# A change to a kernel

A Trainium2 kernel in Tile. Each change is traced through the code before it is run; then its result is given, and at the end why.

## The inputs

From the reference program:

~~~python
kernel_name = 'mk_conv_attn_hybrid_d2_conv_nchw256_99c4c0'
~~~

The reference program's inputs, by name, type and shape:

~~~text
x: float32 [2, 256, 48, 48]
L0_conv_Wq: float32 [256, 256]
L0_conv_bq: float32 [256]
L0_conv_Wk: float32 [256, 256]
L0_conv_bk: float32 [256]
L0_conv_Wv: float32 [256, 256]
L0_conv_bv: float32 [256]
L0_conv_Wp: float32 [64, 2]
L0_conv_bp: float32 [64]
L0_conv_Wfc: float32 [2304, 256]
L0_conv_w1: float32 [256, 1, 3, 3]
L0_conv_w2: float32 [256, 1, 3, 3]
L0_conv_rate1: float32 []
L0_conv_rate2: float32 []
L1_attn_W_in: float32 [1160, 256]
L1_attn_conv_w: float32 [640, 4]
L1_attn_conv_b: float32 [640]
L1_attn_dt_bias: float32 [8]
L1_attn_A_log: float32 [8]
L1_attn_Dp: float32 [8]
L1_attn_gnorm_w: float32 [512]
L1_attn_norm_w: float32 [256]
L1_attn_W_out: float32 [256, 512]
L1_ffn_Wg: float32 [256, 8]
L1_ffn_bg: float32 [8]
L1_ffn_W1: float32 [8, 256, 1024]
L1_ffn_b1: float32 [8, 1024]
L1_ffn_W2: float32 [8, 1024, 256]
L1_ffn_b2: float32 [8, 256]
~~~

## The kernel

This version passes the check below. Parts that the changes do not touch are left out, as marked.

~~~python
from contextlib import ExitStack
import numpy as np
import concourse.bass as bass
import concourse.tile as tile
from concourse import mybir
from concourse._compat import with_exitstack
F32 = mybir.dt.float32
AF = mybir.ActivationFunctionType
ALU = mybir.AluOpType
AX = mybir.AxisListType
P = 128
B, C, H, W = 2, 256, 48, 48
N = H * W
NH = C // P
HD = 64
PAD = 3
HP = H + 2 * PAD
QR, QC = 8, 16
KR, KC = QR + 2 * PAD, QC + 2 * PAD
NKEY = KR * KC
KCH = ((0, 5), (5, 5), (10, 4))
NRB, NCB = H // QR, W // QC
NATT = 3
NEG = -3.0e38
DI, DS, SH = 512, 64, 8
CONV = DI + 2 * DS
NM = CONV // P
DPROJ = 2 * DI + 2 * DS + SH
NJ = 3
TB = NJ * P
NBLK = N // TB
E, HID = 8, 1024
NHC = HID // P
F32_EPS = float(np.finfo(np.float32).eps)
_VEC = {}
_n = 0
for _name, _k in (
    ("bq", NH), ("bk", NH), ("bp", 1), ("w1", NH * 9), ("w2", NH * 9), ("norm_w", NH),
    ("gnorm_w", DI // P), ("conv_w", NM * 4), ("conv_b", NM), ("b1", E * NHC),
):
    _VEC[_name] = (_n, _n + _k)
    _n += _k
NVEC = _n
_ROW = {}
_n = 0
for _name, _k in (
    ("bv", C), ("dt_bias", SH), ("A_log", SH), ("Dp", SH), ("bg", E), ("rate1", 1), ("rate2", 1),
):
    _ROW[_name] = (_n, _n + _k)
    _n += _k
NROW = _n
_CST = {}
_n = 0
for _name, _k in (
    ("ident", P), ("le", P), ("gt", P), ("group", P), ("amask", NKEY), ("rank", E),
):
    _CST[_name] = (_n, _n + _k)
    _n += _k
NCST = _n
def bcast(ap, axis, shape):
    return ap.unsqueeze(axis).to_broadcast(shape)
def together(*streams):
    streams = list(streams)
    while streams:
        for s in list(streams):
            if next(s, StopIteration) is StopIteration:
                streams.remove(s)
        yield
def interleave(*streams):
    for _ in together(*streams):
        pass
class Kernel:
    def __init__(self, ctx, tc, ins, out):
        self.ctx, self.tc, self.nc = ctx, tc, tc.nc
        self.ins, self.out = ins, out
    def pool(self, name, bufs, ctx=None, **kw):
        return (ctx or self.ctx).enter_context(self.tc.tile_pool(name=name, bufs=bufs, **kw))
    def bank(self):
        return self.ps.tile([P, 512], F32, tag="bank", name="bank")
    def banks(self):
        return self.ps2.tile([P, 2, 512], F32, tag="banks", name="banks")
    def setup(self):
        nc, ins = self.nc, self.ins
        self.ps = self.pool("ps", 4, space=bass.MemoryType.PSUM)
        self.ps2 = self.pool("ps2", 2, space=bass.MemoryType.PSUM)
        self.const = const = self.pool("const", 1)
        self.small = self.pool("small", 4)
        cst = const.tile([P, NCST], F32, name="cst")
        nc.sync.dma_start(cst, ins["cst"])
        vec = const.tile([P, NVEC], F32, name="vec")
        nc.sync.dma_start(vec, ins["vec"])
        row = const.tile([P, NROW], F32, name="row")
        nc.sync.dma_start(row, ins["row"].to_broadcast([P, NROW]))
        self.c = {k: cst[:, a:b] for k, (a, b) in _CST.items()}
        self.v = {k: vec[:, a:b] for k, (a, b) in _VEC.items()}
        self.r = {k: row[:, a:b] for k, (a, b) in _ROW.items()}
        self.ident = self.c["ident"]
        self.half = const.tile([P, 8], F32, name="half")
        nc.vector.memset(self.half, -0.5)
        self.ones = const.tile([P, DS], F32, name="ones")
        nc.vector.memset(self.ones, 1.0)
    def rsqrt(self, out, in_, eps, scale=1.0):
        nc = self.nc
        k = in_.shape[-1]
        t = self.small.tile([P, k], F32, tag=f"rs{k}", name="rs")
        nc.vector.tensor_scalar(t, in_, scale, eps, ALU.mult, ALU.add)
        nc.gpsimd.tensor_tensor(out, t, self.half[:, :k], ALU.pow)
    def layer0(self, ctx):
        nc, ins, v, r = self.nc, self.ins, self.v, self.r
        wts = self.pool("l0w", 1, ctx)
        self.xpp = self.pool("xpp", 1, ctx)
        self.att = self.pool("att", NATT, ctx)
        w = {}
        for k in ("Wq", "Wk", "Wv"):
            w[k] = wts.tile([P, NH, C], F32, name=k)
            nc.scalar.dma_start(w[k], ins[k].rearrange("(h p) o -> p h o", p=P))
        wp = wts.tile([2, P], F32, name="wp")
        nc.scalar.dma_start(wp, ins["Wp"])
        pos = self.xpp.tile([2, HP, HP], F32, tag="kp0", name="pos")
        nc.scalar.dma_start(pos, ins["pos"].rearrange("a (r c) -> a r c", r=HP))
        bq8 = wts.tile([P, NH], F32, name="bq8")
        nc.vector.tensor_scalar(bq8, v["bq"], HD ** -0.5, None, ALU.mult)
        bkp = wts.tile([P, NH], F32, name="bkp")
        nc.vector.tensor_scalar(bkp, v["bk"], v["bp"], None, ALU.add)
        w2r = wts.tile([P, NH * 9], F32, name="w2r")
        nc.vector.tensor_scalar(w2r, v["w2"], r["rate2"], None, ALU.mult)
        pe = wts.tile([P, HP, HP], F32, name="pe")
        for g in range(6):
            ps = self.bank()
            nc.tensor.matmul(ps[:, : 9 * HP], lhsT=wp, rhs=pos[:, 9 * g : 9 * g + 9, :], start=True, stop=True)
            nc.scalar.copy(pe[:, 9 * g : 9 * g + 9, :], ps[:, : 9 * HP].rearrange("p (r c) -> p r c", r=9))
        self.l0 = dict(w, bq8=bq8, bkp=bkp, w2r=w2r, pe=pe)
        for b in range(B):
            self.layer0_image(b)
            if b == 0:
                self.scale_weights()
    def group_norm(self, b, h):
        nc = self.nc
        x = self.x[b][:, h, :]
        st = self.small.tile([P, 6, 6], F32, tag="gst", name="gst")
        for i in range(6):
            nc.vector.bn_stats(st[:, i, :], x[:, i * 384 : (i + 1) * 384])
        mv = self.small.tile([P, 2], F32, tag="gmv", name="gmv")
        nc.vector.bn_aggr(mv, st)
        ps = self.bank()
        nc.tensor.matmul(ps[:, 0:1], lhsT=self.c["group"], rhs=mv[:, 0:1], start=True, stop=True)
        mean = self.small.tile([P, 1], F32, tag="gmean", name="gmean")
        nc.vector.tensor_copy(mean, ps[:, 0:1])
        d = self.small.tile([P, 1], F32, tag="gd", name="gd")
        nc.vector.tensor_sub(d, mv[:, 0:1], mean)
        vd = self.small.tile([P, 1], F32, tag="gvd", name="gvd")
        nc.vector.scalar_tensor_tensor(vd, d, d, mv[:, 1:2], ALU.mult, ALU.add)
        ps = self.bank()
        nc.tensor.matmul(ps[:, 0:1], lhsT=self.c["group"], rhs=vd, start=True, stop=True)
        rstd = self.small.tile([P, 1], F32, tag="grstd", name="grstd")
        self.rsqrt(rstd, ps[:, 0:1], 1e-5)
        xp = self.xpp.tile([P, HP, HP], F32, tag=f"xp{h}", name=f"xp{h}")
# ... lines 158 to 170 left out
    def conv_steps(self, b, xp):
        nc = self.nc
        def taps(o, i, w, off, first):
            for k in sorted(range(9), key=lambda k: k != 4):
                di, dj = k // 3 - 1, k % 3 - 1
                r0, r1 = max(0, -di), min(H, H - di)
                c0, c1 = max(0, -dj), min(W, W - dj)
                src = i[:, off + r0 + di : off + r1 + di, off + c0 + dj : off + c1 + dj]
                dst = o[:, r0:r1, c0:c1]
                if first and k == 4:
                    nc.vector.tensor_scalar(dst, src, w[:, k : k + 1], None, ALU.mult)
                else:
                    nc.vector.scalar_tensor_tensor(dst, src, w[:, k : k + 1], dst, ALU.mult, ALU.add)
                if k not in (0, 4):
                    yield
        for h in range(NH):
            cols = slice(9 * h, 9 * h + 9)
            hid = self.att.tile([P, H, W], F32, tag="hid", name="hid", bufs=1)
            yield from taps(hid, xp[h], self.v["w1"][:, cols], PAD, True)
# ... lines 190 to 192 left out
    def layer0_image(self, b):
        nc, l0 = self.nc, self.l0
        xp = [self.group_norm(b, h) for h in range(NH)]
        q, kp = [], []
        for h in range(NH):
            qh = self.xpp.tile([P, NRB, NCB, QR * QC], F32, tag=f"q{h}", name=f"q{h}")
# ... lines 199 to 213 left out
            kh = self.xpp.tile([P, HP, HP], F32, tag=f"kp{h}", name=f"kp{h}")
# ... lines 215 to 227 left out
        def blocks(first):
            for i in range(first, NRB * NCB, NATT):
                yield from self.attend(b, i // NCB, i % NCB, xp, q, kp)
        interleave(*[blocks(i) for i in range(NATT)], self.conv_steps(b, xp))
    def attend(self, b, rb, cb, xp, q, kp):
        nc, l0, att = self.nc, self.l0, self.att
        r0, c0 = rb * QR, cb * QC
        win = att.tile([P, NH, NKEY], F32, tag="win", name="win")
# ... lines 236 to 239 left out
        val = att.tile([P, len(KCH), C], F32, tag="val", name="val")
# ... lines 241 to 249 left out
        prob = att.tile([P, 4, NKEY], F32, tag="prob", name="prob")
        top = self.small.tile([P, 4], F32, tag="top", name="top")
# ... lines 252 to 265 left out
        ntop = self.small.tile([P, 4], F32, tag="ntop", name="ntop")
        nc.vector.tensor_scalar(ntop, top, -1.0, None, ALU.mult)
        den = self.small.tile([P, 4], F32, tag="den", name="den")
# ... lines 269 to 272 left out
        rden = self.small.tile([P, 4], F32, tag="rden", name="rden")
# ... lines 274 to 278 left out
        for h in range(NH):
            pt = att.tile([P, 2, len(KCH), P], F32, tag="pt", name="pt")
# ... lines 281 to 287 left out
            nc.scalar.copy(
                pt[:full, :, :2, :].rearrange("p j i q -> p j (i q)"), ps[:full, :, : 2 * P],
            )
            nc.scalar.copy(pt[:last, :, 2, :], ps[:last, :, 2 * P : 3 * P])
            yield
            po = self.bank()
            for j in range(2):
                a = 2 * h + j
                for i, (kr, nr) in enumerate(KCH):
                    nk = nr * KC
                    nc.tensor.matmul(
                        po[j * HD : (j + 1) * HD, :P], lhsT=val[:nk, i, a * HD : (a + 1) * HD], rhs=pt[:nk, j, i, :],
                        start=i == 0, stop=i == len(KCH) - 1,
                    )
            x = self.x[b][:, h, :].rearrange("p (r c) -> p r c", r=H)[:, r0 : r0 + QR, c0 : c0 + QC]
            nc.vector.tensor_tensor(x, po[:, :P].rearrange("p (r c) -> p r c", r=QR), x, ALU.add)
    def mamba(self, ctx):
        self.m = self.pool("m", 2, ctx)
        self.state, self.halo = {}, {}
        interleave(*[self.mamba_image(b) for b in range(B)])
    def mamba_weights(self):
        nc, ins, r = self.nc, self.ins, self.r
        wts = self.pool("l1w", 1)
        win = wts.tile([P, NH, DPROJ], F32, name="win")
        nc.sync.dma_start(win, ins["W_in"].rearrange("(h p) o -> p h o", p=P))
        wout = wts.tile([P, DI // P, C], F32, name="wout")
        nc.sync.dma_start(wout, ins["W_out"].rearrange("(h p) o -> p h o", p=P))
        wg = wts.tile([P, NH, E], F32, name="wg")
        nc.sync.dma_start(wg, ins["Wg"].rearrange("(h p) o -> p h o", p=P))
        b2 = wts.tile([E, C], F32, name="b2")
        nc.sync.dma_start(b2, ins["b2"])
        na = wts.tile([P, SH], F32, name="na")
        nc.scalar.activation(na, r["A_log"], AF.Exp)
        nc.vector.tensor_scalar(na, na, -1.0, None, ALU.mult)
        self.l1 = dict(win=win, wout=wout, wg=wg, b2=b2, na=na)
    def scale_weights(self):
        nc, l1, v = self.nc, self.l1, self.v
        for name, norm, n in (("win", "norm_w", NH), ("wout", "gnorm_w", DI // P)):
            for k in range(n):
                w = l1[name][:, k, :]
                nc.gpsimd.tensor_scalar(w, w, v[norm][:, k : k + 1], None, ALU.mult)
    def transposes(self, out, pieces, engine=None):
        nc = self.nc
        ps = self.bank()
        n = 0
        for piece in pieces:
            k = piece.shape[0]
            nc.tensor.transpose(ps[: piece.shape[-1], n : n + k], piece, self.ident[:k, :k])
            n += k
        (engine or nc.scalar.copy)(out, ps[:, :n])
    def halves(self, ap):
        return ap.rearrange("p (k q) -> p k q", k=NH)
    def residual(self, g, j):
        b, blk = divmod(g, NBLK)
        return self.x[b][:, :, blk * TB + j * P : blk * TB + (j + 1) * P]
    def layer_norm(self, t, eps):
        nc, small, nj = self.nc, self.small, len(t)
        st = small.tile([P, nj, 6], F32, tag=f"lst{nj}", name="lst")
        mv = small.tile([P, nj, 2], F32, tag=f"lmv{nj}", name="lmv")
        for j in range(nj):
            nc.vector.bn_stats(st[:, j, :], t[j])
            nc.vector.bn_aggr(mv[:, j, :], st[:, j, :])
        rstd = small.tile([P, nj], F32, tag=f"lrs{nj}", name="lrs")
        self.rsqrt(rstd, mv[:, :, 1], eps)
        return mv, rstd
    def project(self, ps, lhs, rhs):
        for k in range(NH):
            self.nc.tensor.matmul(ps, lhsT=lhs(k), rhs=rhs(k), start=k == 0, stop=k == NH - 1)
    def mamba_image(self, b):
        tail = iter(())
        for blk in range(NBLK):
            block = {}
            yield from together(self.mamba_front(b, blk, block), tail)
            tail = iter(())
            for j in range(NJ):
                yield from together(self.scan_chunk(b, blk, j, block), tail)
                tail = self.mamba_tail(b * NBLK + blk, j, block)
        yield from tail
    def mamba_front(self, b, blk, block):
        nc, l1, small = self.nc, self.l1, self.small
        t0 = blk * TB
        win = l1["win"]
        t = self.m.tile([P, NJ, C], F32, tag="al", name="t")
# ... lines 371 to 374 left out
        ms = small.tile([P, NJ], F32, tag="ms", name="ms")
        nc.vector.tensor_mul(ms, rs, rs)
        nc.vector.tensor_mul(ms, ms, mv[:, :, 1])
        rr = small.tile([P, NJ], F32, tag="rr", name="rr")
        self.rsqrt(rr, ms, F32_EPS)
        u = self.m.tile([P, NJ, C], F32, tag="mt", name="u")
# ... lines 381 to 391 left out
        xn = self.m.tile([P, NH, TB], F32, tag="xn", name="xn")
# ... lines 393 to 395 left out
        raw = self.m.tile([P, NM, TB + 3], F32, tag="raw", name="raw")
# ... lines 397 to 404 left out
        self.halo[b] = small.tile([P, NM, 3], F32, tag=f"halo{b}", name="halo", bufs=2)
        nc.vector.tensor_copy(self.halo[b], raw[:, :, TB : TB + 3])
        yield
        xc = self.m.tile([P, NM, TB], F32, tag="xc", name="xc")
# ... lines 409 to 419 left out
        ct = self.m.tile([DS, TB], F32, tag="ct", name="ct")
        nc.sync.dma_start(ct, xc[DS:P, NM - 1, :])
        z = self.m.tile([P, NJ, DI], F32, tag="z", name="z")
# ... lines 423 to 429 left out
        dt = small.tile([P, NJ, SH], F32, tag="dt", name="dt")
        nc.vector.tensor_tensor(
            dt, pd[:, : NJ * SH].rearrange("p (j s) -> p j s", j=NJ), bcast(self.r["dt_bias"], 1, [P, NJ, SH]), ALU.add
        )
        self.softplus(dt)
        a = small.tile([P, NJ, SH], F32, tag="a", name="a")
        nc.vector.tensor_tensor(a, dt, bcast(l1["na"], 1, [P, NJ, SH]), ALU.mult)
        lg = small.tile([P, NJ, E], F32, tag="lg", name="lg")
        block.update(xc=xc, bt=bt, ct=ct, z=z, dt=dt, a=a, lg=lg)
    def mamba_tail(self, g, j, block):
        nc, l1, small, lg, y = self.nc, self.l1, self.small, block["lg"], block["y", j]
        sq = self.m.tile([P, DI], F32, tag="yi", name="sq")
        ss = small.tile([P, 1], F32, tag="ss", name="ss")
        nc.scalar.activation(sq, y, AF.Square, accum_out=ss)
        rg = small.tile([P, 1], F32, tag="rg", name="rg")
        self.rsqrt(rg, ss, 1e-5, 1.0 / DI)
        yield
        yt = self.m.tile([P, DI // P, P], F32, tag="yt", name="yt")
        self.transposes(
            yt.rearrange("p k q -> p (k q)"), [y[:, k * P : (k + 1) * P] for k in range(DI // P)]
        )
        yield
        ps = self.bank()
        for k in range(DI // P):
            nc.tensor.matmul(
                ps[:, :C], lhsT=yt[:, k, :], rhs=l1["wout"][:, k, :], start=k == 0, stop=k == DI // P - 1
            )
        hj = self.residual(g, j)
        nc.vector.scalar_tensor_tensor(hj, self.halves(ps[:, :C]), rg, hj, ALU.mult, ALU.add)
        mv2, rs2 = self.layer_norm([hj], 1e-5)
        u2 = self.m.tile([P, C], F32, tag="yt", name="u2")
        nc.vector.tensor_scalar(self.halves(u2), hj, mv2[:, 0, 0:1], rs2, ALU.subtract, ALU.mult)
        yield
        u2t = self.u2t[g][:, :, j * P : (j + 1) * P]
        ps = self.bank()
        for k in range(NH):
            nc.tensor.transpose(ps[:, k * P : (k + 1) * P], u2[:, k * P : (k + 1) * P], self.ident)
        nc.scalar.copy(u2t, ps[:, :C].rearrange("p (k q) -> p k q", k=NH))
        yield
        ps = self.bank()
        self.project(ps[:, :E], lambda k: u2t[:, k, :], lambda k: l1["wg"][:, k, :])
        nc.vector.tensor_tensor(lg[:, j, :], ps[:, :E], self.r["bg"], ALU.add)
        if j == NJ - 1:
            self.gate(g, lg)
    def softplus(self, x):
        nc, small = self.nc, self.small
        e, w, c = (small.tile([P, NJ, SH], F32, tag=f"sp{k}", name=f"sp{k}") for k in range(3))
        nc.vector.tensor_scalar(e, x, -1.0, None, ALU.mult)
        nc.vector.tensor_tensor(e, e, x, ALU.min)
        nc.scalar.activation(e, e, AF.Exp)
        nc.vector.tensor_scalar(w, e, 1.0, None, ALU.add)
        nc.vector.tensor_scalar(c, w, -1.0, None, ALU.add)
        nc.vector.tensor_sub(c, e, c)
        nc.vector.reciprocal(e, w)
        nc.vector.tensor_mul(c, c, e)
        nc.scalar.activation(w, w, AF.Ln)
        nc.vector.tensor_add(w, w, c)
        nc.vector.scalar_tensor_tensor(x, x, 0.0, w, ALU.max, ALU.add)
    def scan_chunk(self, b, blk, j, block):
        xc, bt, ct, dt, a = (block[k] for k in ("xc", "bt", "ct", "dt", "a"))
        first = blk == 0 and j == 0
        nc, small, le, gt = self.nc, self.small, self.c["le"], self.c["gt"]
        cols = slice(j * P, (j + 1) * P)
        aj, dtj = a[:, j, :], dt[:, j, :]
        hp = lambda ap: ap.rearrange("p (s q) -> p s q", s=SH)
        al = self.m.tile([P, SH, P], F32, tag="al", name="al")
        nc.gpsimd.tensor_tensor(al, bcast(le, 1, [P, SH, P]), bcast(aj, 2, [P, SH, P]), ALU.mult)
        pg = self.bank()
        nc.tensor.matmul(pg[:, 0:P], lhsT=bt[:, cols], rhs=ct[:, cols], start=True, stop=True)
        nc.tensor.matmul(pg[:, P : P + SH], lhsT=le, rhs=aj, start=True, stop=True)
        nc.tensor.matmul(pg[:, P + SH : P + 2 * SH], lhsT=gt, rhs=aj, start=True, stop=True)
        nc.tensor.matmul(pg[:DS, P + 2 * SH : P + 3 * SH], lhsT=self.ones, rhs=aj, start=True, stop=True)
        nc.tensor.transpose(pg[:, 256 : 256 + DS], bt[:, cols], self.ident[:DS, :DS])
        gm = self.m.tile([P, P], F32, tag="gm", name="gm")
        nc.vector.tensor_tensor(gm, pg[:, 0:P], le, ALU.mult)
        ex = small.tile([P, 2 * SH], F32, tag="ex", name="ex")
        nc.scalar.activation(ex, pg[:, P : P + 2 * SH], AF.Exp)
        et = small.tile([DS, SH], F32, tag="et", name="et")
        nc.scalar.activation(et, pg[:DS, P + 2 * SH : P + 3 * SH], AF.Exp)
        btt = self.m.tile([P, DS], F32, tag="btt", name="btt")
        nc.scalar.copy(btt, pg[:, 256 : 256 + DS])
        xt = self.m.tile([P, DI], F32, tag="xt", name="xt")
        self.transposes(xt, [xc[:, k, cols] for k in range(DI // P)])
        xd = self.m.tile([P, DI], F32, tag="xd", name="xd")
        nc.vector.tensor_tensor(hp(xd), hp(xt), bcast(dtj, 2, [P, SH, HD]), ALU.mult)
        xw = self.m.tile([P, DI], F32, tag="xw", name="xw")
        nc.gpsimd.tensor_tensor(hp(xw), hp(xd), bcast(ex[:, SH:], 2, [P, SH, HD]), ALU.mult)
        yield
        pd = self.banks()
        for k in range(2):
            nc.tensor.matmul(
                pd[:, k, :], lhsT=gt, rhs=al[:, 4 * k : 4 * k + 4, :].rearrange("p s t -> p (s t)"),
                start=True, stop=True,
            )
        mt = self.m.tile([P, SH, P], F32, tag="mt", name="mt")
        nc.scalar.activation(mt.rearrange("p s t -> p (s t)"), pd.rearrange("p k t -> p (k t)"), AF.Exp)
        nc.vector.tensor_tensor(mt, mt, bcast(gm, 1, [P, SH, P]), ALU.mult)
        y = self.m.tile([P, DI], F32, tag="y", name="y", bufs=4)
        nc.gpsimd.tensor_tensor(hp(y), hp(xt), bcast(self.r["Dp"], 2, [P, SH, HD]), ALU.mult)
        yield
        old = self.state.get(b)
        if not first:
            ps = self.bank()
            nc.tensor.matmul(ps, lhsT=ct[:, cols], rhs=old, start=True, stop=True)
            yi = self.m.tile([P, DI], F32, tag="yi", name="yi")
            nc.vector.tensor_tensor(hp(yi), hp(ps), bcast(ex[:, :SH], 2, [P, SH, HD]), ALU.mult)
            nc.gpsimd.tensor_add(y, y, yi)
        pst = self.bank()
        nc.tensor.matmul(pst[:DS, :], lhsT=btt, rhs=xw, start=True, stop=True)
        state = self.state[b] = small.tile([DS, DI], F32, tag=f"state{b}", name="state", bufs=2)
        if first:
            nc.vector.tensor_copy(state, pst[:DS, :])
        else:
            nc.vector.tensor_tensor(hp(state), hp(old), bcast(et, 2, [DS, SH, HD]), ALU.mult)
            nc.vector.tensor_add(state, pst[:DS, :], state)
        yield
        py = self.bank()
        for s in range(SH):
            nc.tensor.matmul(
                py[:, s * HD : (s + 1) * HD], lhsT=mt[:, s, :], rhs=xd[:, s * HD : (s + 1) * HD], start=True, stop=True
            )
        nc.vector.tensor_add(y, py, y)
        nc.gpsimd.tensor_mul(y, y, block["z"][:, j, :])
        block["y", j] = y
    def gate(self, g, lg):
        nc, small = self.nc, self.small
        shape = [P, NJ, E]
        rank = bcast(self.c["rank"], 1, shape)
        def first_max(name, x):
            top = small.tile([P, NJ], F32, tag=f"top{name}", name="top")
            nc.vector.tensor_reduce(top, x, AX.X, ALU.max)
            oh = small.tile(shape, F32, tag=f"oh{name}", name="oh")
            nc.vector.tensor_tensor(oh, x, bcast(top, 2, shape), ALU.is_equal)
            nc.vector.tensor_tensor(oh, oh, rank, ALU.mult)
            pick = small.tile([P, NJ], F32, tag=f"pick{name}", name="pick")
            nc.vector.tensor_reduce(pick, oh, AX.X, ALU.max)
            nc.vector.tensor_tensor(oh, rank, bcast(pick, 2, shape), ALU.is_equal)
            return top, oh
        top1, oh1 = first_max("1", lg)
        rest = small.tile(shape, F32, tag="rest", name="rest")
        nc.vector.scalar_tensor_tensor(rest, oh1, NEG, lg, ALU.mult, ALU.add)
        top2, oh2 = first_max("2", rest)
        e = small.tile([P, NJ], F32, tag="ge", name="ge")
        nc.vector.tensor_sub(e, top2, top1)
        nc.scalar.activation(e, e, AF.Exp)
        s = small.tile([P, NJ], F32, tag="gs", name="gs")
        nc.vector.tensor_scalar(s, e, 1.0, None, ALU.add)
        nc.vector.reciprocal(s, s)
        w = self.w[g]
        nc.vector.tensor_tensor(oh2, oh2, bcast(e, 2, shape), ALU.mult)
        nc.vector.tensor_add(w, oh1, oh2)
        nc.vector.tensor_tensor(w, w, bcast(s, 2, shape), ALU.mult)
        for j in range(NJ):
            ps = self.bank()
            nc.tensor.transpose(ps[:E, 0:P], w[:, j, :], self.ident)
            wt = small.tile([E, P], F32, tag="wt", name="wt")
            nc.scalar.copy(wt, ps[:E, 0:P])
            ps = self.bank()
            nc.tensor.matmul(ps[:, :C], lhsT=wt, rhs=self.l1["b2"], start=True, stop=True)
            hj = self.residual(g, j)
            nc.vector.tensor_add(hj, self.halves(ps[:, :C]), hj)
    def experts(self, ctx):
        nc, ins = self.nc, self.ins
        wp = self.pool("ew", 2, ctx)
        hp = self.pool("eh", 2, ctx)
        for e in range(E):
            w1 = wp.tile([P, NH, HID], F32, tag="w1", name="w1")
            nc.sync.dma_start(w1, ins["W1"][e].rearrange("(k p) o -> p k o", p=P))
            w2 = wp.tile([P, NHC, C], F32, tag="w2", name="w2")
            nc.scalar.dma_start(w2, ins["W2"][e].rearrange("(k p) o -> p k o", p=P))
            for g in range(B * NBLK):
                hid = hp.tile([P, NHC, TB], F32, tag="hid", name="hid")
                for c in range(NHC):
                    ps = self.bank()
                    for k in range(NH):
                        nc.tensor.matmul(
                            ps[:, :TB], lhsT=w1[:, k, c * P : (c + 1) * P], rhs=self.u2t[g][:, k, :],
                            start=k == 0, stop=k == NH - 1,
                        )
                    nc.scalar.activation(
                        hid[:, c, :], ps[:, :TB], AF.Gelu, bias=self.v["b1"][:, e * NHC + c : e * NHC + c + 1]
                    )
                for j in range(NJ):
                    po = self.ps2.tile([P, 2, 512], F32, tag="banks", name="po")[:, 0, :C]
                    for c in range(NHC):
                        nc.tensor.matmul(
                            po, lhsT=hid[:, c, j * P : (j + 1) * P], rhs=w2[:, c, :], start=c == 0, stop=c == NHC - 1
                        )
                    hj = self.residual(g, j)
                    nc.vector.scalar_tensor_tensor(hj, self.halves(po), self.w[g][:, j, e : e + 1], hj, ALU.mult, ALU.add)
                if e == E - 1:
                    self.store(hp, g)
    def store(self, pool, g):
        b, blk = divmod(g, NBLK)
        for k in range(NH):
            o = pool.tile([P, TB], F32, tag="o", name="o")
            self.transposes(o, [self.residual(g, j)[:, k, :] for j in range(NJ)], self.nc.vector.tensor_copy)
            self.nc.sync.dma_start(self.out[b, k * P : (k + 1) * P, blk * TB : (blk + 1) * TB], o)
    def run(self):
        nc = self.nc
        self.setup()
        xpool = self.pool("x", 1)
        self.x = [xpool.tile([P, NH, N], F32, name=f"x{b}") for b in range(B)]
        for b in range(B):
            for h in range(NH):
                nc.sync.dma_start(self.x[b][:, h, :], self.ins["x"][b, h * P : (h + 1) * P, :])
        self.mamba_weights()
        with ExitStack() as l0:
            self.layer0(l0)
        up = self.pool("u2t", 1)
        self.u2t = [up.tile([P, NH, TB], F32, name=f"u2t{g}") for g in range(B * NBLK)]
        self.w = [up.tile([P, NJ, E], F32, name=f"w{g}") for g in range(B * NBLK)]
        with ExitStack() as l1:
            self.mamba(l1)
        with ExitStack() as ffn:
            self.experts(ffn)
@with_exitstack
def tile_kernel(ctx, tc, ins, out):
    Kernel(ctx, tc, ins, out).run()
def _constants():
    i = np.arange(P)
    le = (i[:, None] <= i[None, :]).astype(np.float32)
    group = np.where(i[:, None] // 8 == i[None, :] // 8, np.float32(1 / 8), np.float32(0)).astype(np.float32)
    q, key = np.arange(QR * QC), np.arange(NKEY)
    dr = key[None, :] // KC - q[:, None] // QC
    dc = key[None, :] % KC - q[:, None] % QC
    near = (dr >= 0) & (dr <= 2 * PAD) & (dc >= 0) & (dc <= 2 * PAD)
    amask = np.where(near, np.float32(0), np.float32(NEG))
    rank = np.tile(np.arange(E, 0, -1, dtype=np.float32), (P, 1))
    parts = {"ident": np.eye(P, dtype=np.float32), "le": le, "gt": np.ascontiguousarray(1 - le), "group": group,
             "amask": amask, "rank": rank}
    cst = np.concatenate([parts[k] for k in _CST], axis=1).astype(np.float32)
    lin = np.linspace(-1.0, 1.0, W, dtype=np.float32)
    loc = np.stack([np.tile(lin[None, :], (H, 1)), np.tile(lin[:, None], (1, W))])
    pos = np.pad(loc, ((0, 0), (PAD, PAD), (PAD, PAD)), mode="reflect").reshape(2, HP * HP)
    return {"cst": cst, "pos": np.ascontiguousarray(pos)}
def _arrays(i):
    i = {k: np.asarray(a) for k, a in i.items()}
    l0 = lambda k: i["L0_conv_" + k]
    at = lambda k: i["L1_attn_" + k]
    ff = lambda k: i["L1_ffn_" + k]
    cols = lambda a: a.reshape(-1, P).T
    taps = lambda a, k: a.reshape(-1, P, k).transpose(1, 0, 2).reshape(P, -1)
    vec = {
        "bq": cols(l0("bq")), "bk": cols(l0("bk")), "bp": cols(np.tile(l0("bp"), 2)),
        "w1": taps(l0("w1"), 9), "w2": taps(l0("w2"), 9), "norm_w": cols(at("norm_w")),
        "gnorm_w": cols(at("gnorm_w")), "conv_w": taps(at("conv_w"), 4), "conv_b": cols(at("conv_b")),
        "b1": cols(ff("b1")),
    }
    row = {
        "bv": l0("bv"), "dt_bias": at("dt_bias"), "A_log": at("A_log"), "Dp": at("Dp"), "bg": ff("bg"),
        "rate1": l0("rate1").reshape(1), "rate2": l0("rate2").reshape(1),
    }
    out = {
        "x": i["x"].reshape(B, C, N),
        "Wq": l0("Wq").T, "Wk": l0("Wk").T, "Wv": l0("Wv").T,
        "Wp": np.tile(l0("Wp").T, (1, 2)),
        "W_in": at("W_in").T, "W_out": at("W_out").T,
        "Wg": ff("Wg"), "W1": ff("W1"), "W2": ff("W2"), "b2": ff("b2"),
        "vec": np.concatenate([vec[k] for k in _VEC], axis=1),
        "row": np.concatenate([row[k] for k in _ROW])[None, :],
        **_constants(),
    }
    return {k: np.ascontiguousarray(a) for k, a in out.items()}
def kernel(**inputs):
    import concourse.bacc as bacc
    from concourse.bass_utils import run_bass_kernel_spmd
    arrays = _arrays(inputs)
    nc = bacc.Bacc("TRN2", target_bir_lowering=False, num_devices=1)
    ins = {
        k: nc.dram_tensor(f"in_{k}", a.shape, mybir.dt.from_np(a.dtype), kind="ExternalInput").ap()
        for k, a in arrays.items()
    }
    out = nc.dram_tensor("out", (B, C, N), F32, kind="ExternalOutput").ap()
    with tile.TileContext(nc) as tc:
        tile_kernel(tc, ins, out)
    r = run_bass_kernel_spmd(nc, [{f"in_{k}": a for k, a in arrays.items()}], core_ids=[0])
    return r.results[0]["out"].reshape(B, C, H, W)
~~~

## The check

Each version is built for the chip and then run in the instruction-level simulator with its race detector on. The run must end, and the outputs must be finite and agree with the reference within bounds. A version can fail by a data race, a semaphore race, a deadlock, NaN or inf, wrong values, a read of memory that it has not written, or a refusal by the build. The simulator fills memory that was never written with NaN and refuses most reads of bytes that still belong to an earlier tile. Tile gives a tile its slot at its first write; tiles of one tag take their slots in the order in which the code first writes them, while other ready work may be reordered; a deadlock over slots is found when the kernel is built.

## Change 1, to the kernel above

~~~diff
--- before.py
+++ after.py
@@ -5,6 +5,7 @@
 from concourse import mybir
 from concourse._compat import with_exitstack
 F32 = mybir.dt.float32
+I32 = mybir.dt.int32
 AF = mybir.ActivationFunctionType
 ALU = mybir.AluOpType
 AX = mybir.AxisListType
@@ -31,12 +32,17 @@
 NBLK = N // TB
 E, HID = 8, 1024
 NHC = HID // P
+TR = 256
+CAP = B * N
+NT = 2 * B * N // TR + E - 1
+NROWS = E * CAP + (E - 1) * TR
+WCOL = NH * HID + NHC * C + NHC + C
 F32_EPS = float(np.finfo(np.float32).eps)
 _VEC = {}
 _n = 0
 for _name, _k in (
     ("bq", NH), ("bk", NH), ("bp", 1), ("w1", NH * 9), ("w2", NH * 9), ("norm_w", NH),
-    ("gnorm_w", DI // P), ("conv_w", NM * 4), ("conv_b", NM), ("b1", E * NHC),
+    ("gnorm_w", DI // P), ("conv_w", NM * 4), ("conv_b", NM),
 ):
     _VEC[_name] = (_n, _n + _k)
     _n += _k
@@ -53,6 +59,7 @@
 _n = 0
 for _name, _k in (
     ("ident", P), ("le", P), ("gt", P), ("group", P), ("amask", NKEY), ("rank", E),
+    ("base", E), ("thr", CAP // TR), ("tri", E * E), ("tid", NT),
 ):
     _CST[_name] = (_n, _n + _k)
     _n += _k
@@ -97,7 +104,7 @@
         self.ident = self.c["ident"]
         self.half = const.tile([P, 8], F32, name="half")
         nc.vector.memset(self.half, -0.5)
-        self.ones = const.tile([P, DS], F32, name="ones")
+        self.ones = const.tile([P, P], F32, name="ones")
         nc.vector.memset(self.ones, 1.0)
     def rsqrt(self, out, in_, eps, scale=1.0):
         nc = self.nc
@@ -314,12 +321,10 @@
         nc.sync.dma_start(wout, ins["W_out"].rearrange("(h p) o -> p h o", p=P))
         wg = wts.tile([P, NH, E], F32, name="wg")
         nc.sync.dma_start(wg, ins["Wg"].rearrange("(h p) o -> p h o", p=P))
-        b2 = wts.tile([E, C], F32, name="b2")
-        nc.sync.dma_start(b2, ins["b2"])
         na = wts.tile([P, SH], F32, name="na")
         nc.scalar.activation(na, r["A_log"], AF.Exp)
         nc.vector.tensor_scalar(na, na, -1.0, None, ALU.mult)
-        self.l1 = dict(win=win, wout=wout, wg=wg, b2=b2, na=na)
+        self.l1 = dict(win=win, wout=wout, wg=wg, na=na)
     def scale_weights(self):
         nc, l1, v = self.nc, self.l1, self.v
         for name, norm, n in (("win", "norm_w", NH), ("wout", "gnorm_w", DI // P)):
@@ -457,10 +462,11 @@
         hj = self.residual(g, j)
         nc.vector.scalar_tensor_tensor(hj, self.halves(ps[:, :C]), rg, hj, ALU.mult, ALU.add)
         mv2, rs2 = self.layer_norm([hj], 1e-5)
-        u2 = self.m.tile([P, C], F32, tag="yt", name="u2")
+        u2 = self.m.tile([P, C], F32, tag="u2", name="u2", bufs=2 * NJ + 2)
+        block["u2", j] = u2
         nc.vector.tensor_scalar(self.halves(u2), hj, mv2[:, 0, 0:1], rs2, ALU.subtract, ALU.mult)
         yield
-        u2t = self.u2t[g][:, :, j * P : (j + 1) * P]
+        u2t = self.m.tile([P, NH, P], F32, tag="u2t", name="u2t")
         ps = self.bank()
         for k in range(NH):
             nc.tensor.transpose(ps[:, k * P : (k + 1) * P], u2[:, k * P : (k + 1) * P], self.ident)
@@ -470,7 +476,7 @@
         self.project(ps[:, :E], lambda k: u2t[:, k, :], lambda k: l1["wg"][:, k, :])
         nc.vector.tensor_tensor(lg[:, j, :], ps[:, :E], self.r["bg"], ALU.add)
         if j == NJ - 1:
-            self.gate(g, lg)
+            self.gate(g, lg, [block["u2", i] for i in range(NJ)])
     def softplus(self, x):
         nc, small = self.nc, self.small
         e, w, c = (small.tile([P, NJ, SH], F32, tag=f"sp{k}", name=f"sp{k}") for k in range(3))
@@ -498,7 +504,7 @@
         nc.tensor.matmul(pg[:, 0:P], lhsT=bt[:, cols], rhs=ct[:, cols], start=True, stop=True)
         nc.tensor.matmul(pg[:, P : P + SH], lhsT=le, rhs=aj, start=True, stop=True)
         nc.tensor.matmul(pg[:, P + SH : P + 2 * SH], lhsT=gt, rhs=aj, start=True, stop=True)
-        nc.tensor.matmul(pg[:DS, P + 2 * SH : P + 3 * SH], lhsT=self.ones, rhs=aj, start=True, stop=True)
+        nc.tensor.matmul(pg[:DS, P + 2 * SH : P + 3 * SH], lhsT=self.ones[:, :DS], rhs=aj, start=True, stop=True)
         nc.tensor.transpose(pg[:, 256 : 256 + DS], bt[:, cols], self.ident[:DS, :DS])
         gm = self.m.tile([P, P], F32, tag="gm", name="gm")
         nc.vector.tensor_tensor(gm, pg[:, 0:P], le, ALU.mult)
@@ -551,7 +557,7 @@
         nc.vector.tensor_add(y, py, y)
         nc.gpsimd.tensor_mul(y, y, block["z"][:, j, :])
         block["y", j] = y
-    def gate(self, g, lg):
+    def gate(self, g, lg, u2):
         nc, small = self.nc, self.small
         shape = [P, NJ, E]
         rank = bcast(self.c["rank"], 1, shape)
@@ -569,61 +575,132 @@
         rest = small.tile(shape, F32, tag="rest", name="rest")
         nc.vector.scalar_tensor_tensor(rest, oh1, NEG, lg, ALU.mult, ALU.add)
         top2, oh2 = first_max("2", rest)
-        e = small.tile([P, NJ], F32, tag="ge", name="ge")
-        nc.vector.tensor_sub(e, top2, top1)
-        nc.scalar.activation(e, e, AF.Exp)
-        s = small.tile([P, NJ], F32, tag="gs", name="gs")
-        nc.vector.tensor_scalar(s, e, 1.0, None, ALU.add)
-        nc.vector.reciprocal(s, s)
         w = self.w[g]
-        nc.vector.tensor_tensor(oh2, oh2, bcast(e, 2, shape), ALU.mult)
-        nc.vector.tensor_add(w, oh1, oh2)
-        nc.vector.tensor_tensor(w, w, bcast(s, 2, shape), ALU.mult)
+        nc.vector.tensor_sub(w[:, :, 1], top2, top1)
+        nc.scalar.activation(w[:, :, 1], w[:, :, 1], AF.Exp)
+        nc.vector.tensor_scalar(w[:, :, 0], w[:, :, 1], 1.0, None, ALU.add)
+        nc.vector.reciprocal(w[:, :, 0], w[:, :, 0])
+        nc.vector.tensor_mul(w[:, :, 1], w[:, :, 1], w[:, :, 0])
+        cnt = small.tile(shape, F32, tag="cnt", name="cnt")
+        nc.vector.tensor_add(cnt, oh1, oh2)
+        ps = self.bank()
+        flat = cnt.rearrange("p j e -> p (j e)")
+        nc.tensor.matmul(ps[:, 0 : NJ * E], lhsT=self.c["le"], rhs=flat, start=True, stop=True)
+        nc.tensor.matmul(ps[:, NJ * E : 2 * NJ * E], lhsT=self.ones, rhs=flat, start=True, stop=True)
+        place = small.tile(shape, F32, tag="place", name="place")
         for j in range(NJ):
-            ps = self.bank()
-            nc.tensor.transpose(ps[:E, 0:P], w[:, j, :], self.ident)
-            wt = small.tile([E, P], F32, tag="wt", name="wt")
-            nc.scalar.copy(wt, ps[:E, 0:P])
-            ps = self.bank()
-            nc.tensor.matmul(ps[:, :C], lhsT=wt, rhs=self.l1["b2"], start=True, stop=True)
-            hj = self.residual(g, j)
-            nc.vector.tensor_add(hj, self.halves(ps[:, :C]), hj)
+            nc.vector.tensor_add(place[:, j, :], ps[:, j * E : (j + 1) * E], self.taken)
+            nc.vector.tensor_add(self.taken, ps[:, (NJ + j) * E : (NJ + j + 1) * E], self.taken)
+        rowf = small.tile([P, NJ, 2], F32, tag="rowf", name="rowf")
+        for k, oh in enumerate((oh1, oh2)):
+            nc.vector.tensor_tensor(oh, oh, place, ALU.mult)
+            nc.vector.tensor_reduce(rowf[:, :, k], oh, AX.X, ALU.add)
+        rows = self.rows[g]
+        nc.vector.tensor_copy(rows, rowf)
+        for j in range(NJ):
+            for k in range(2):
+                nc.gpsimd.indirect_dma_start(
+                    self.xs, bass.IndirectOffsetOnAxis(ap=rows[:, j, k : k + 1], axis=0), u2[j], None
+                )
+    def plan(self):
+        nc, small = self.nc, self.small
+        n, k, tri, tid = P, CAP // TR, self.c["tri"], self.c["tid"]
+        rows = small.tile([n, E], F32, tag="prows", name="prows", bufs=1)
+        nc.vector.tensor_sub(rows, self.taken, self.c["base"])
+        full = small.tile([n, E, k], F32, tag="pfull", name="pfull", bufs=1)
+        nc.vector.tensor_tensor(full, bcast(rows, 2, [n, E, k]), bcast(self.c["thr"], 1, [n, E, k]), ALU.is_gt)
+        tiles = small.tile([n, E], F32, tag="ptiles", name="ptiles", bufs=1)
+        nc.vector.tensor_reduce(tiles, full, AX.X, ALU.add)
+        sums = small.tile([n, E, E], F32, tag="psums", name="psums", bufs=1)
+        nc.vector.tensor_tensor(sums, bcast(tiles, 1, [n, E, E]), tri.rearrange("p (a b) -> p a b", a=E), ALU.mult)
+        end = small.tile([n, E], F32, tag="pend", name="pend", bufs=1)
+        nc.vector.tensor_reduce(end, sums, AX.X, ALU.add)
+        shape = [n, NT, E]
+        done = small.tile(shape, F32, tag="pdone", name="pdone", bufs=1)
+        nc.vector.tensor_tensor(done, bcast(tid, 2, shape), bcast(end, 1, shape), ALU.is_ge)
+        which = small.tile([n, NT], F32, tag="pwhich", name="pwhich", bufs=1)
+        nc.vector.tensor_reduce(which, done, AX.X, ALU.add)
+        nc.vector.tensor_tensor(done, done, bcast(end, 1, shape), ALU.mult)
+        begin = small.tile([n, NT], F32, tag="pbegin", name="pbegin", bufs=1)
+        nc.vector.tensor_reduce(begin, done, AX.X, ALU.max)
+        nc.vector.tensor_sub(begin, tid, begin)
+        nc.vector.tensor_scalar(begin, begin, float(TR), None, ALU.mult)
+        nc.vector.scalar_tensor_tensor(begin, which, float(CAP), begin, ALU.mult, ALU.add)
+        nc.vector.tensor_scalar(which, which, float(E - 1), float(P), ALU.min, ALU.mult)
+        where = small.tile([n, 2, NT], I32, tag="pwhere", name="pwhere", bufs=1)
+        nc.vector.tensor_copy(where[:, 0, :], begin)
+        nc.vector.tensor_copy(where[:, 1, :], which)
+        return where
+    def value(self, ap, engines, most):
+        loads, v = self.nc.values_load_multi_w_load_instructions(
+            ap, engines, min_val=0, max_val=most, bass_reorder=False,
+            skip_runtime_bounds_check_because="plan() computes it from counts that sum to 2 B N",
+        )
+        for i in loads:
+            self.tc.keep_in_program_order(i)
+        return v[0]
     def experts(self, ctx):
         nc, ins = self.nc, self.ins
         wp = self.pool("ew", 2, ctx)
         hp = self.pool("eh", 2, ctx)
-        for e in range(E):
-            w1 = wp.tile([P, NH, HID], F32, tag="w1", name="w1")
-            nc.sync.dma_start(w1, ins["W1"][e].rearrange("(k p) o -> p k o", p=P))
-            w2 = wp.tile([P, NHC, C], F32, tag="w2", name="w2")
-            nc.scalar.dma_start(w2, ins["W2"][e].rearrange("(k p) o -> p k o", p=P))
-            for g in range(B * NBLK):
-                hid = hp.tile([P, NHC, TB], F32, tag="hid", name="hid")
+        where = self.plan()
+        sp = [mybir.EngineType.SP]
+        def fetch(i):
+            row = self.value(where[0:1, 0, i : i + 1], sp, NROWS - TR)
+            part = self.value(where[0:1, 1, i : i + 1], sp, (E - 1) * P)
+            x = hp.tile([P, TR // P, C], F32, tag="ex", name="ex")
+            nc.sync.dma_start(x, self.xs[bass.ds(row, TR), :].rearrange("(j p) c -> p j c", p=P))
+            wt = wp.tile([P, WCOL], F32, tag="wt", name="wt")
+            self.tc.keep_in_program_order(nc.sync.dma_start(wt, ins["We"][bass.ds(part, P), :]))
+            return row, x, wt
+        fetched = [fetch(i) for i in range(2)]
+        for i in range(NT):
+            row, x, wt = fetched[i]
+            w1 = wt[:, : NH * HID].rearrange("p (k o) -> p k o", k=NH)
+            w2 = wt[:, NH * HID : NH * HID + NHC * C].rearrange("p (k o) -> p k o", k=NHC)
+            b1, b2 = wt[:, WCOL - C - NHC : WCOL - C], wt[:, WCOL - C :]
+            xt = hp.tile([P, NH, TR], F32, tag="ext", name="ext")
+            self.transposes(
+                xt.rearrange("p k q -> p (k q)"),
+                [x[:, j, k * P : (k + 1) * P] for k in range(NH) for j in range(TR // P)], nc.vector.tensor_copy,
+            )
+            hid = hp.tile([P, NHC, TR], F32, tag="hid", name="hid")
+            for c in range(NHC):
+                ps = self.bank()
+                for k in range(NH):
+                    nc.tensor.matmul(
+                        ps[:, :TR], lhsT=w1[:, k, c * P : (c + 1) * P], rhs=xt[:, k, :],
+                        start=k == 0, stop=k == NH - 1,
+                    )
+                nc.scalar.activation(hid[:, c, :], ps[:, :TR], AF.Gelu, bias=b1[:, c : c + 1])
+            y = hp.tile([P, TR // P, C], F32, tag="ey", name="ey")
+            for j in range(TR // P):
+                po = self.ps2.tile([P, 2, 512], F32, tag="banks", name="po")[:, 0, :C]
                 for c in range(NHC):
-                    ps = self.bank()
-                    for k in range(NH):
-                        nc.tensor.matmul(
-                            ps[:, :TB], lhsT=w1[:, k, c * P : (c + 1) * P], rhs=self.u2t[g][:, k, :],
-                            start=k == 0, stop=k == NH - 1,
-                        )
-                    nc.scalar.activation(
-                        hid[:, c, :], ps[:, :TB], AF.Gelu, bias=self.v["b1"][:, e * NHC + c : e * NHC + c + 1]
+                    nc.tensor.matmul(
+                        po, lhsT=hid[:, c, j * P : (j + 1) * P], rhs=w2[:, c, :], start=c == 0, stop=c == NHC - 1
                     )
-                for j in range(NJ):
-                    po = self.ps2.tile([P, 2, 512], F32, tag="banks", name="po")[:, 0, :C]
-                    for c in range(NHC):
-                        nc.tensor.matmul(
-                            po, lhsT=hid[:, c, j * P : (j + 1) * P], rhs=w2[:, c, :], start=c == 0, stop=c == NHC - 1
-                        )
-                    hj = self.residual(g, j)
-                    nc.vector.scalar_tensor_tensor(hj, self.halves(po), self.w[g][:, j, e : e + 1], hj, ALU.mult, ALU.add)
-                if e == E - 1:
-                    self.store(hp, g)
+                nc.vector.tensor_add(y[:, j, :], po, b2)
+            nc.sync.dma_start(self.ys[bass.ds(row, TR), :].rearrange("(j p) c -> p j c", p=P), y)
+            if i + 2 < NT:
+                fetched.append(fetch(i + 2))
+        for g in range(B * NBLK):
+            for j in range(NJ):
+                hj = self.residual(g, j)
+                for k in range(2):
+                    yk = hp.tile([P, C], F32, tag="yk", name="yk", bufs=8)
+                    nc.gpsimd.indirect_dma_start(
+                        yk, None, self.ys, bass.IndirectOffsetOnAxis(ap=self.rows[g][:, j, k : k + 1], axis=0)
+                    )
+                    nc.vector.scalar_tensor_tensor(
+                        hj, self.halves(yk), self.w[g][:, j, k : k + 1], hj, ALU.mult, ALU.add
+                    )
+            self.store(hp, g)
     def store(self, pool, g):
         b, blk = divmod(g, NBLK)
         for k in range(NH):
-            o = pool.tile([P, TB], F32, tag="o", name="o")
-            self.transposes(o, [self.residual(g, j)[:, k, :] for j in range(NJ)], self.nc.vector.tensor_copy)
+            o = pool.tile([P, TB], F32, tag="o", name="o", bufs=4)
+            self.transposes(o, [self.residual(g, j)[:, k, :] for j in range(NJ)])
             self.nc.sync.dma_start(self.out[b, k * P : (k + 1) * P, blk * TB : (blk + 1) * TB], o)
     def run(self):
         nc = self.nc
@@ -634,11 +711,21 @@
             for h in range(NH):
                 nc.sync.dma_start(self.x[b][:, h, :], self.ins["x"][b, h * P : (h + 1) * P, :])
         self.mamba_weights()
+        self.xs = nc.dram_tensor("xs", (NROWS, C), F32).ap()
+        self.ys = nc.dram_tensor("ys", (NROWS, C), F32).ap()
         with ExitStack() as l0:
+            z, n = NROWS * C // P // 64, 8
+            zero = self.pool("zero", 1, l0).tile([P, z], F32, name="zero")
+            nc.gpsimd.memset(zero, 0.0)
+            flat = self.xs.rearrange("(p r) c -> p (r c)", p=P).rearrange("p (a n z) -> a p n z", n=n, z=z)
+            for a in range(64 // n):
+                nc.sync.dma_start(flat[a], bcast(zero, 1, [P, n, z]))
             self.layer0(l0)
-        up = self.pool("u2t", 1)
-        self.u2t = [up.tile([P, NH, TB], F32, name=f"u2t{g}") for g in range(B * NBLK)]
-        self.w = [up.tile([P, NJ, E], F32, name=f"w{g}") for g in range(B * NBLK)]
+        up = self.pool("route", 1)
+        self.w = [up.tile([P, NJ, 2], F32, name=f"w{g}") for g in range(B * NBLK)]
+        self.rows = [up.tile([P, NJ, 2], I32, name=f"rows{g}") for g in range(B * NBLK)]
+        self.taken = up.tile([P, E], F32, name="taken")
+        nc.vector.tensor_copy(self.taken, self.c["base"])
         with ExitStack() as l1:
             self.mamba(l1)
         with ExitStack() as ffn:
@@ -657,7 +744,11 @@
     amask = np.where(near, np.float32(0), np.float32(NEG))
     rank = np.tile(np.arange(E, 0, -1, dtype=np.float32), (P, 1))
     parts = {"ident": np.eye(P, dtype=np.float32), "le": le, "gt": np.ascontiguousarray(1 - le), "group": group,
-             "amask": amask, "rank": rank}
+             "amask": amask, "rank": rank,
+             "base": np.tile(np.arange(E, dtype=np.float32) * CAP - 1, (P, 1)),
+             "thr": np.tile(np.arange(CAP // TR, dtype=np.float32) * TR, (P, 1)),
+             "tri": np.tile(np.tril(np.ones((E, E), np.float32)).reshape(1, -1), (P, 1)),
+             "tid": np.tile(np.arange(NT, dtype=np.float32), (P, 1))}
     cst = np.concatenate([parts[k] for k in _CST], axis=1).astype(np.float32)
     lin = np.linspace(-1.0, 1.0, W, dtype=np.float32)
     loc = np.stack([np.tile(lin[None, :], (H, 1)), np.tile(lin[:, None], (1, W))])
@@ -674,8 +765,11 @@
         "bq": cols(l0("bq")), "bk": cols(l0("bk")), "bp": cols(np.tile(l0("bp"), 2)),
         "w1": taps(l0("w1"), 9), "w2": taps(l0("w2"), 9), "norm_w": cols(at("norm_w")),
         "gnorm_w": cols(at("gnorm_w")), "conv_w": taps(at("conv_w"), 4), "conv_b": cols(at("conv_b")),
-        "b1": cols(ff("b1")),
     }
+    rows = lambda a: a.reshape(E, -1, P, a.shape[-1]).transpose(0, 2, 1, 3).reshape(E, P, -1)
+    experts = np.concatenate(
+        [rows(ff("W1")), rows(ff("W2")), ff("b1").reshape(E, NHC, P).transpose(0, 2, 1),
+         np.broadcast_to(ff("b2")[:, None, :], (E, P, C))], axis=2)
     row = {
         "bv": l0("bv"), "dt_bias": at("dt_bias"), "A_log": at("A_log"), "Dp": at("Dp"), "bg": ff("bg"),
         "rate1": l0("rate1").reshape(1), "rate2": l0("rate2").reshape(1),
@@ -685,7 +779,7 @@
         "Wq": l0("Wq").T, "Wk": l0("Wk").T, "Wv": l0("Wv").T,
         "Wp": np.tile(l0("Wp").T, (1, 2)),
         "W_in": at("W_in").T, "W_out": at("W_out").T,
-        "Wg": ff("Wg"), "W1": ff("W1"), "W2": ff("W2"), "b2": ff("b2"),
+        "Wg": ff("Wg"), "We": experts.reshape(E * P, WCOL),
         "vec": np.concatenate([vec[k] for k in _VEC], axis=1),
         "row": np.concatenate([row[k] for k in _ROW])[None, :],
         **_constants(),
~~~

### Trace

1. The diff by hunk.
 - New constants: TR=256, CAP=4608, NT=43, NROWS=38656, WCOL=4360.
 - `vec` loses `b1` (64 columns). `cst` gains `base`, `thr`, `tri`, `tid` (8+18+64+43=133 columns).
 - `ones` grows to [P,P], and scan uses `self.ones[:, :DS]`.
 - `b2` leaves pool `l1w`.
 - `mamba_tail`: `u2` gets its own tag with 8 bufs, and `u2t` becomes a tile of pool `m`.
 - `gate`: `w[g]` holds two weights per token. Counts go through two matmuls in one bank, `taken` advances, and rows are scattered to DRAM `xs`.
 - `plan`, `value` and `experts`: run-time row and weight offsets, `ys` stores, gathers.
 - `store`: 4 bufs, ScalarE copies.
 - `run`: DRAM `xs` and `ys`, pool `zero` on the layer-0 stack, pool `route`.
 - Host: packed `We`.

2. Are the scatter rows right? `base` is e·4608−1. For block 0, `place` is the inclusive prefix (`le` as lhsT gives the sum over k<=m) plus `taken`, so the first token of expert e lands on e·4608 and the n-th on e·4608+n−1. `taken` then adds the column total from `ones`. All values stay below 2^24, so fp32 holds them. The one-hot product summed over E yields one row index, and `tensor_copy` casts it to I32. Two picks of one token are different experts, so rows are unique within and across scatters.

3. Does `plan` give legal offsets? `taken - base` is the count, and `is_gt` against 0,256,...,4352 counts ceil(count/256). `end` is the lower-triangular prefix sum. For tid 0 with a populated expert 0, `which`=0 and `begin`=0. For a middle tile, `begin` is the largest finished end, so (tid−begin)·256 + which·4608 stays inside that expert's 18 tiles. For tid 42 with only 36 real tiles, `which`=8 and the row is 36864+6·256=38400 = NROWS−TR, exactly the bound. The weight part is clamped to 7·128. Empty experts repeat an end and are counted in `which`. The arithmetic is sound.

4. Is padding ever read unwritten? z = 38656·256/128/64 = 1208, and 8·8·1208 = 77312 = 302·256, so the eight stores cover `xs` completely. Padding rows and spare tiles read zeros. Every gathered `ys` row is inside a stored tile.

5. PSUM: the two count matmuls use columns 0:24 and 24:48 of one bank, each `start=True, stop=True`. The second clears bits, not data, as the Trainium skill's PSUM page states, and nothing accumulates afterwards. The expert transpose packs 4·128 = 512 columns, one bank. `po` still fits.

6. Slot cycles: can `u2` run out? Each image holds at most three until its gate, so 6 of 8. `fetch(i+2)` is written after the readers of tile i, and `ex` and `wt` have two slots, so the trip i=0 releases what i=2 needs. The SP queue sees store i before the fetch of i+2, and store i needs the data of no fetch later than fetch i.

7. Does the weight layout match? `rows(W1)` gives [E,P,k·o] with source row k·128+p, and `w1` is viewed as "(k o)". `b1` is transposed to [P,NHC]. `b1` sits at WCOL−C−NHC and `b2` at WCOL−C. They match.

8. DRAM order: zero stores, scatters and run-time slices touch plain `nc.dram_tensor` bytes. The visible code has no manual wait, and ordering rests on Tile's access tracking. The Trainium skill does not say how that tracking treats a run-time slice. This stays a residual doubt, not a demonstrated fault.

9. Space during layer 0: `zero` adds 4832 bytes while `small` also gains the plan's tags. Do they fit? The total is near the limit, so it is added in bytes per partition, padded to 32.
 - const: cst 3872, vec 288, row 1184, half 32, ones 512 = 5888.
 - x: 36864.
 - l1w: 9280+4096+64+32 = 13472.
 - l0w: 6144+512+32+32+96+11680 = 18496.
 - xpp: four of 11680 and two of 9216 = 65152.
 - att: 3·(2464+3072+4928+3072)=40608, plus `hid` 9216 = 49824.
 - zero: 4832.
 These come to 194528.

10. `small` is opened in `setup` and lives to the end.
 - Layer 0: rs1 and rs3 256, gst 640, five group tags 640, top/ntop/den/rden 512.
 - Norm tags: 384+128+512, ms and rr 256.
 - Mamba: halo 256, dt/a/lg 1152, ss/rg 256, softplus 1152, ex 256, et 128, state 2·2·2048 = 8192.
 - Gate: top and pick 512, oh 768, rest 384, cnt and place 768, rowf 128.
 - Plan: 32+576+32+256+32+1376+192+192+352 = 3040.
 The sum is 20320.

11. Total: 194528+20320 = 214848. The SBUF page of the Trainium skill gives 224 KiB less 16 KiB of descriptor scratch, about 208 KiB = 212992. The overrun is 1856 bytes. Unseen tiles in the omitted lines could only raise it.

12. Does this accounting agree with the passing version? There, layer 0 has no `zero`, `b2` is 1024, const 5344, and `small` 18688 (without cnt, place, rowf and plan, with ge, gs and wt), giving 208864, which fits. Its mamba phase is 5344+36864+14496+18688+36864+1152+98944 = 212352, which also fits by about 500 bytes. The model and limit are consistent with the passing code, and the layer-0 peak is new.

13. What could close it? If a pool claimed space per tag only on first use, the gate, mamba and plan tags would not count in layer 0 and the sum would fit easily. The printed code cannot settle that; a pool reserving all its tags for its lifetime is the more natural reading.

14. Later phases shrink: the 36864-byte `u2t` pool is gone against 8192+2048 for the new tags. Experts holds about 77 KB resident plus 34880 for weights and under 45 KB for `eh`. They fit.

15. Weighing: routing arithmetic, PSUM, slots and layouts hold. DRAM ordering is a possible but unproved fault. The layer-0 space sum exceeds the limit by 1856 bytes and, if pools reserve fully, is met at build on every schedule. The forecast is a build refusal for space, with real uncertainty from step 13.

Verdict before the run: the build refuses it (chance of passing: 42 in 100).

### Result

The version was refused by the build.

~~~text
ValueError: Not enough space for pool "att" with 48.65625 kb per partition, max_allocated=0 in MemoryType.SB. There was 46.6875 kb per partition left
  Pool allocated at kernel.py:84
  line 799, in kernel: tile_kernel(tc, ins, out)
~~~

## Trying a fix

Steps 9 to 11 found it: `att` asks 48.65625 kb (49824 bytes), 46.6875 kb (47808) is left, so 2016 bytes are missing, 160 more than step 11's count. `zero` holds 4832 bytes throughout layer 0 but supplies only zeros; a shorter tile repeated more often suffices.

~~~diff
--- before.py
+++ after.py
@@ -715,9 +715,9 @@
         self.ys = nc.dram_tensor("ys", (NROWS, C), F32).ap()
         with ExitStack() as l0:
-            z, n = NROWS * C // P // 64, 8
+            z, n = NROWS * C // P // 256, 32
             zero = self.pool("zero", 1, l0).tile([P, z], F32, name="zero")
             nc.gpsimd.memset(zero, 0.0)
             flat = self.xs.rearrange("(p r) c -> p (r c)", p=P).rearrange("p (a n z) -> a p n z", n=n, z=z)
-            for a in range(64 // n):
+            for a in range(256 // n):
                 nc.sync.dma_start(flat[a], bcast(zero, 1, [P, n, z]))
             self.layer0(l0)
~~~

With `z` = 302, `zero` takes 1208 bytes, 1216 padded: 3616 fewer against 2016 missing, so `att` fits with 1600 spare. Eight stores of 32 × 302 columns still cover all 77312. The broadcast only has more, shorter runs. Mamba needs about 186528 bytes, and the expert phase less. The refused build never brought the scatters, run-time slices and DRAM ordering to the simulator, so a hidden second fault there is the main risk. Chance of passing: 77 in 100.

The patched version passed the check.

The run confirms that a smaller `zero` lets `att` fit and that the scatters, run-time slices and `ys` traffic, which the refused build never brought to the simulator, pass the check there; the patched version was not run on a chip. The patch cures the fault and gives up no part of the change, since all of `xs` is still zeroed. The forecast's 1600 spare bytes and its totals for the later phases are counts that the run did not print, and the mamba total also passes over lines that are left out.

## Why change 1 failed

A pool must fit in what the pools still open leave of each partition; the message applies that rule, and the Trainium skill's SBUF page gives the roughly 208 KiB usable. Before the change there was no `zero` on the layer-0 stack, so `att`, itself unchanged, fitted beside `l0w` and `xpp`. By the trace's counts `const` grows by 544 bytes and `small` by 1632, while `l1w` loses 1024: that growth alone would have fitted, and only with `zero` does it not.

On a chip. The build refuses this version, so no program exists and nothing reaches a chip.

The trace in hindsight. The forecast of a refusal was right. Steps 9 to 11 decided it, and the message settles step 13's doubt, since the open pools left too little for `att`. Step 11's "The overrun is 1856 bytes", a figure that step 15 repeats, is false: 49824 − 47808 = 2016. The left-out layer-0 and front lines do not explain the 160-byte difference: it lies in the limit of about 208 KiB that step 11 took as 212992, since the trace's 165024 bytes before `att` and the 47808 left make 212832. Step 8's ordering doubt is not settled by the refusal; the patched version passed in the simulator with those DRAM accesses unchanged apart from the zero stores' shape. Step 4's claim that `xs` is covered holds: 64 · 1208 = 77312.

To carry over. When a change adds a tile to a stack that already runs near the SBUF limit, add its bytes, and the growth of every pool still open, to each phase in which they are open. The peak can move: by the trace's counts it was in mamba before this change and in layer 0 after it.
